# A change to a kernel

A Trainium2 kernel in raw Bass. Each change is traced through the code before it is run; then its result is given, and at the end why.

## The inputs

The reference program's inputs, by name, type and shape:

~~~text
x: float32 [16, 64, 256]
ctx_2048: float32 [16, 64, 256]
mask_BxS2_bk0: bool [16, 64]
g_xattn: float32 [2]
g_ffn: float32 [2]
L0_xattn_w: float32 [256]
L0_xattn_u: float32 [256]
L0_ffn_w_gate_up: float32 [2048, 256]
L0_ffn_w_proj: float32 [256, 1024]
L1_ffn_weight: float32 [256, 256]
L1_ffn_weight_scale: float32 []
L1_ffn_bias: float32 [256]
~~~

## The kernel

This version passes the check below. Parts that the changes do not touch are left out, as marked.

~~~python
from contextlib import ExitStack
import concourse.bass as bass
from concourse import mybir
from concourse.alu_op_type import AluOpType as ALU
ACT = mybir.ActivationFunctionType
AX_X = mybir.AxisListType.X
F32 = mybir.dt.float32
BF16 = mybir.dt.bfloat16
FP16 = mybir.dt.float16
U16 = mybir.dt.uint16
U32 = mybir.dt.uint32
U8 = mybir.dt.uint8
P = 128
LN_EPS = 1e-5
# ... lines 15 to 21 stand in the diff
FP8_MAX = 448.0
FP8_SCALE_MIN = 1e-7
# ... lines 24 to 26 left out
def gated_blocks(nc, x, ctx_in, mask, g_xattn, g_ffn, w_decay, u_bonus, w_gate_up, w_proj,
                 w_lin, w_lin_scale, b_lin, out):
    B, T, C = x.shape
    H = w_proj.shape[1]
    NTOK = B * T
    TILES = NTOK // P
    CHUNKS = 2
    TPC = TILES // CHUNKS
    CT = TPC * P
    BPC = B // CHUNKS
    CH = C // P
    HT = H // P
    RG = 4
    PAIRS = 6
    UNITS = 2 * TILES
# ... lines 42 to 51 stand in the diff
    assert (C, T, H, CT) == (256, 64, 1024, 512)
    with ExitStack() as ctx:
        def sb(name, shape, dt=F32):
            return ctx.enter_context(nc.sbuf_tensor(name, shape, dt))
        def sem(name):
            return ctx.enter_context(nc.semaphore(name))
        ps = ctx.enter_context(nc.psum_tensor("ps", [P, 8, 512], F32))
        xs = sb("xs", [P, TILES, C])
        ctx_sb = sb("ctx_sb", [P, TILES, C])
        xn = sb("xn", [P, TILES, C])
        ctxT = sb("ctxT", [P, CH, NTOK])
        wgu_raw = sb("wgu_raw", [P, RG, 4, C])
        wp_raw = sb("wp_raw", [P, 2, H])
        wlin_raw = sb("wlin_raw", [P, 2, C])
        wT = sb("wT", [P, PAIRS, 1024], BF16)
        wabs = sb("wabs", [P, PAIRS, 1024], BF16)
        wscale = sb("wscale", [P, PAIRS, 1024], BF16)
        wmask = sb("wmask", [P, 2, 1024], BF16)
# ... lines 70 to 81 stand in the diff
        minus_half = sb("minus_half", [P, TPC])
        t_row = sb("t_row", [GUARD_ROWS, CT], BF16)
        ngrow = sb("ngrow", [1, C])
        ngres = sb("ngres", [1, C])
        ngres2 = sb("ngres2", [1, C], BF16)
        ngparts = sb("ngparts", [GUARD_ROWS, C], BF16)
# ... lines 88 to 92 left out
        tg = sb("tg", [P, 4])
        dec = sb("dec", [P, CH, BPC * (T + 1)])
        kv = sb("kv", [P, CHUNKS * CH, 2, BPC, T + 1])
# ... lines 96 to 100 left out
        ve = sb("ve", [P, 4, TILES])
        rstd = sb("rstd", [P, 4, TILES])
        nmean = sb("nmean", [P, TILES])
        shift = sb("shift", [P, TILES])
        xhi = sb("xhi", [P, CHUNKS, CH, CT], FP16)
        xlo = sb("xlo", [P, CHUNKS, CH, CT], FP16)
        gmax_all = sb("gmax_all", [P, 2])
# ... lines 108 to 118 left out
        neg_ident = sb("neg_ident", [P, P], FP16)
# ... lines 120 to 129 left out
        E = sb("E", [P, TILES, P])
# ... lines 131 to 147 left out
        ET = wp_raw[:, 0, :]
# ... lines 149 to 152 left out
        xq = wabs[:, 0:2, :]
# ... lines 154 to 158 left out
        in_wlin = sem("in_wlin")
        in_wu = sem("in_wu")
# ... lines 161 to 167 stand in the diff
        xleft_ps = sem("xleft_ps")
        in_gates = sem("in_gates")
# ... lines 170 to 175 left out
        spread_0 = sem("spread_0")
# ... lines 177 to 184 left out
        GV_ready = sem("GV_ready")
# ... lines 186 to 188 left out
        G_ready = sem("G_ready")
# ... lines 190 to 195 left out
        yT_ready = sem("yT_ready")
        res_ready = [sem(f"res_ready{i}") for i in range(4)]
        mv_ready = [sem(f"mv_ready{i}") for i in range(4)]
        ve_ready = sem("ve_ready")
        rstd_ready = [sem(f"rstd_ready{i}") for i in range(4)]
        xn_ready = [sem(f"xn_ready{i}") for i in range(4)]
        xn_ready_act = sem("xn_ready_act")
# ... lines 203 to 206 left out
        wT_ready = sem("wT_ready")
        wabs_ready = sem("wabs_ready")
        wsum_ps = sem("wsum_ps")
        wsc_ready = sem("wsc_ready")
        wmag_ready = sem("wmag_ready")
        wq_ready = sem("wq_ready")
        gmax_done = sem("gmax_done")
# ... lines 214 to 216 left out
        xnT_ps = sem("xnT_ps")
        xhi_ready = sem("xhi_ready")
        xlo_ready = sem("xlo_ready")
# ... lines 220 to 228 left out
        neg_ready = sem("neg_ready")
# ... lines 230 to 269 left out
        def unit(n):
            if n < 2 * TPC:
                return n % TPC, n // TPC
            return n // 2, n % 2
        def proj_at(i):
# ... lines 275 to 280 stand in the diff
        def by_half(a):
            return a.rearrange("p (c t) -> p c t", c=CH)
# ... lines 283 to 290 left out
        def _(sp):
            for n, (t0, t1) in enumerate(X_PIECES):
                sp.dma_start(xs[:, t0:t1, :], x_t[:, t0:t1, :]).then_inc(in_x[n], 16)
                if n == 1:
                    sp.dma_start(ctx_sb[:, 0:TPC, :], ctx_t[:, 0:TPC, :]).then_inc(in_ctx[0], 16)
            for g in ROW_GROUPS[:2]:
                sp.dma_start(wgu_raw[:, g, :, :], wgu_t[g]).then_inc(in_wgu[g], 16)
            sp.dma_start(ctx_sb[:, TPC:TILES, :], ctx_t[:, TPC:TILES, :]).then_inc(in_ctx[1], 16)
# ... lines 299 to 310 left out
        def _(pool):
            own = [0]
            def link(ins):
                own[0] += 1
                ins.then_inc(own_p, 1)
                pool.wait_ge(own_p, own[0])
            pool.memset(ident[:, :], 0.0).then_inc(ident_0, 1)
            pool.wait_ge(ident_0, 1)
            pool.affine_select(out=ident[:, :], in_=ident[:, :], compare_op=ALU.not_equal, fill=1.0, base=0,
                               pattern=[[-1, P]], channel_multiplier=1).then_inc(ident_ready, 1)
            pool.memset(minus_half[:, :], -0.5)
            pool.iota(t_row[:, :], pattern=[[0, BPC], [1, T]], base=0, channel_multiplier=0,
                      allow_small_or_imprecise_dtypes=True).then_inc(const_ready, 1)
            pool.memset(kv.rearrange("p k w b t -> p (k w b) t")[:, :, 0:1], 0.0).then_inc(edges_ready, 1)
# ... lines 325 to 338 stand in the diff
                link(pool.tensor_scalar(ve[:, stage, tiles], mv[:, stage, tiles, 1], LN_EPS, 1.0, ALU.add, ALU.mult))
                pool.tensor_tensor(rstd[:, stage, tiles], ve[:, stage, tiles], minus_half[:, 0:n],
# ... lines 341 to 356 stand in the diff
            pool.tensor_scalar(bias_g[:, :], bias_bc[:, :], tg[:, 3:4], 0.0, ALU.mult, ALU.add).then_inc(bias_ready, 1)
            def weight_part(n):
                if n == 0:
                    pool.wait_ge(wl_f, 1)
                    ins = pool.tensor_scalar(wl_parts[:, 0, :, :], wl[:, :, :], 1.0, 0.0, ALU.mult, ALU.add)
                elif n == 1:
                    ins = pool.tensor_tensor(wl_res[:, 0, :, :], wl[:, :, :], wl_parts[:, 0, :, :], ALU.subtract)
                elif n == 2:
                    ins = pool.tensor_scalar(wl_parts[:, 1, :, :], wl_res[:, 0, :, :], 1.0, 0.0, ALU.mult, ALU.add)
                else:
                    ins = pool.tensor_tensor(wl_parts[:, 2, :, :], wl_res[:, 0, :, :], wl_parts[:, 1, :, :], ALU.subtract)
                ins.then_inc(wl_ready, 1)
            def mean_square(q):
                first, n = PARTS[q]
                tiles = slice(first, first + n)
                pool.wait_ge(sq_ready, 2 * (first + n))
                link(pool.tensor_tensor(msum[:, tiles], ssq[:, 0, tiles], ssq[:, 1, tiles], ALU.add))
                link(pool.tensor_scalar(msq[:, tiles], msum[:, tiles], 1.0 / H, rms_eps[:, 0:1], ALU.mult, ALU.add))
# ... lines 375 to 381 stand in the diff
                weight_part(n)
            mean_square(0)
            power(2, 0, 4, 2)
            mean_square(1)
            power(2, 4, 2, 3)
# ... lines 387 to 400 left out
        def _(act):
# ... lines 402 to 406 left out
            act.preload_act_table_set("exp_and_others")
            act.wait_ge(gates_ps, 1)
            act.activation(tg[:, :], ps[:, 6, 0:4], ACT.Tanh).then_inc(tg_ready, 1)
# ... lines 410 to 416 stand in the diff
                act.activation(dec[:, c, :], dec_ones[:, :], ACT.Copy, scale=decay[:, c:c + 1]).then_inc(dec_ready, 1)
            def front_values(h):
                for c in range(CH):
                    act.wait_ge(vT_ready, CH * h + c + 1)
                    act.activation(ctxT[:, c, h * CT:(h + 1) * CT], ps[:, 2 + c, :], ACT.Copy).then_inc(ctxT_ready, 1)
            def front_keys(h):
                if h == 0:
                    act.wait_ge(edges_ready, 1)
                for c in range(CH):
                    k = CH * h + c
                    kps = ps[:, c, :].rearrange("p (b t) -> p b t", t=T)
                    act.wait_ge(kT_ready, k + 1)
                    act.activation(kv[:, k, 0, :, 1:T + 1], kps, ACT.Exp).then_inc(G_ready, 1)
            def invert(k):
                act.wait_ge(den_ready, k + 1)
                act.activation(den[:, k, :], den[:, k, :], ACT.Ln).then_inc(ln_den, 1)
# ... lines 433 to 439 stand in the diff
                ins.then_inc(xn_ready_act, 1)
            def weights_in(p):
                act.wait_ge(wT_ps, p + 1)
                act.activation(wT[:, p, :], ps[:, 4 + 2 * (p % 2):6 + 2 * (p % 2), :].rearrange("p a b -> p (a b)"), ACT.Copy).then_inc(wT_ready, 1)
            def rest_in(n):
                p = QUANT_ORDER[n]
# ... lines 446 to 459 stand in the diff
            weights_in(1)
# ... lines 461 to 476 stand in the diff
                act.wait_ge(gate_ps, n + 1)
                if n >= 2:
# ... lines 479 to 484 left out
            def h_high(n):
                act.wait_ge(hT_ps, n + 1)
                act.activation(hhi[:, n % 2, :], ps[:, 3, :], ACT.Copy).then_inc(hhi_ready, 1)
            def h_low(n):
                act.wait_ge(left_ps, n + 1)
                act.activation(hlo[:, n % 2, :], ps[:, 3, :], ACT.Copy).then_inc(hlo_ready, 1)
# ... lines 491 to 495 left out
            def channels_in(out, q, ps_sem, done):
                first, n = PARTS[q]
                for k, bank in enumerate(SPACE[q]):
# ... lines 499 to 501 left out
                    act.activation(out[:, :, t0:t0 + m * P],
                                   ps[:, bank, 0:CH * m * P].rearrange("p (c t) -> p c t", c=CH), ACT.Copy).then_inc(done, 1)
# ... lines 504 to 510 left out
            def attn_in(q):
                first, n = PARTS[q]
                act.wait_ge(ET_ps, q + 1)
                act.activation(ET[:, first * P:(first + n) * P], ps[:, SPACE[q][-1], 0:n * P], ACT.Copy).then_inc(ET_ready, 1)
            for n in range(UNITS):
# ... lines 516 to 528 left out
                if n == 5:
                    act.preload_act_table_set("natural_log_exp_and_others")
                    invert(2)
# ... lines 532 to 540 stand in the diff
            h_high(UNITS - 1)
            h_low(UNITS - 1)
            act.preload_act_table_set("natural_log_exp_and_others")
# ... lines 544 to 548 left out
            channels_in(qT, 3, qT_ps, qT_ready)
            attn_in(1)
# ... lines 551 to 557 stand in the diff
            channels_in(xn3T, 2, xn3T_ps, xn3T_ready)
            channels_in(xn3T, 3, xn3T_ps, xn3T_ready)
            act.wait_ge(xn3T_ready, 5)
            act.wait_ge(finv_ready, 1)
            def over_scale(out, k, done):
                act.activation(out, xn3T[:, :, 2 * k * P:2 * (k + 1) * P], ACT.Copy,
# ... lines 564 to 568 left out
            for k in range(4):
                act.wait_ge(lin_ps, k + 1)
                act.activation(res[:, 2 * k:2 * k + 2, :].rearrange("p i c -> p (i c)"), ps[:, LAST_BANK[k], :], ACT.Copy).then_inc(fin_ready, 1)
        @block.tensor
        def _(pe):
# ... lines 574 to 582 left out
            def front_keys(h):
                pe.wait_ge(xn_ready[0], h + 1)
# ... lines 585 to 587 left out
                for c in range(CH):
                    if h > 0:
                        pe.wait_ge(G_ready, CH * (h - 1) + c + 1)
# ... lines 591 to 593 left out
                    mm = pe.matmul(ps[:, c, :], ngparts[0:GUARD_ROWS, c * P:(c + 1) * P], t_row[0:GUARD_ROWS, :],
                                   start=False, stop=True, skip_group_check=True)
                    mm.then_inc(kT_ready, 1)
            def weight_transposes(p):
# ... lines 598 to 604 left out
                bank = 4 + 2 * (p % 2)
                for a in range(2):
                    for i in range(4):
# ... lines 608 to 612 left out
                        t = pe.transpose(ps[:, bank + a, i * P:(i + 1) * P], src, ident[:, :])
                t.then_inc(wT_ps, 1)
            def weight_sums(p):
# ... lines 616 to 629 stand in the diff
                if n == 0:
                    pe.wait_ge(wT_ready, PAIRS)
                    pe.wait_ge(spread_ready, 1)
# ... lines 633 to 653 stand in the diff
                pe.wait_ge(amax_ready, 1)
                pe.transpose(ps[:, 7, 0:P], amax1[:, :].broadcast_to([P, P]), ident[:, :]).then_inc(aspread_ps, 1)
            def y_back(h):
                pe.wait_ge(y_ready, CH * (h + 1))
                if h == 0:
                    pe.wait_ge(ctxT_ready, CHUNKS * CH)
                else:
                    pe.wait_ge(rest_ready, PAIRS)
                    pe.wait_ge(wl_f, 1)
                for i in range(TPC):
                    for c in range(CH):
                        o = (i % 2) * C + c * P
# ... lines 666 to 691 stand in the diff
                for k, bank in enumerate(SPACE[q]):
                    for c in range(CH):
                        for i in range(m):
                            o = (c * m + i) * P
                            t = pe.transpose(ps[:, bank, o:o + P], xn[:, first + 2 * k + i, c * P:(c + 1) * P], ident[:, :])
                    t.then_inc(ready, 1)
            def products(n, up):
                i, f = unit(n)
                h, o = i // TPC, (i % TPC) * P
                bank = 1 + n % 2 if up else 0
                for c in range(CH):
                    w = wT[:, 2 * f + up, c * 512:(c + 1) * 512]
                    pe.matmul(ps[:, bank, :], xhi[:, h, c, o:o + P], w, start=(c == 0), stop=False)
                    mm = pe.matmul(ps[:, bank, :], xlo[:, h, c, o:o + P], w, start=False, stop=(c == CH - 1))
                return mm
# ... lines 707 to 718 stand in the diff
            def up(n):
                if n == 0:
                    pe.wait_ge(wq_ready, WQ_UP[0])
                if n == TPC:
# ... lines 723 to 734 left out
            def h_left(n):
                pe.wait_ge(hhi_ready, n + 1)
                pe.matmul(ps[:, 3, :], neg_ident[:, :], hhi[:, n % 2, :], start=False, stop=True,
                          skip_group_check=True).then_inc(left_ps, 1)
            def project(n):
                i, f = unit(n)
                if n == 0:
                    pe.wait_ge(gmax_done, 1)
                    pe.wait_ge(wT_ready, PAIRS)
# ... lines 744 to 746 left out
                if n == 8:
                    pe.wait_ge(res_ready[2], 1)
                if n == 12:
                    pe.wait_ge(res_ready[2], 2)
# ... lines 751 to 753 left out
                for j in range(4):
                    for part, first in ((hhi, True), (hlo, False)):
                        mm = pe.matmul(proj_at(i), part[:, n % 2, j * P:(j + 1) * P],
# ... lines 757 to 759 left out
                if f == 1:
                    mm.then_inc(proj_ps, 1)
            def scores(q):
                first, n = PARTS[q]
                pe.wait_ge(qT_ready, sum(len(SPACE[r]) for r in range(q + 1)))
                for i in range(n):
                    for s in range(2):
                        r = (first + i) * P + 64 * s
                        for c in range(CH):
                            mm = pe.matmul(ps[64 * s:64 * s + 64, SPACE[q][0], i * T:(i + 1) * T],
                                           qT[:, c, r:r + 64], ctxT[:, c, r:r + 64],
                                           start=(c == 0), stop=(c == CH - 1))
                mm.then_inc(sc_ps, 1)
# ... lines 773 to 779 left out
            def attend(q):
                first, n = PARTS[q]
                pe.wait_ge(ET_ready, q + 1)
                for i in range(n):
                    mm = pe.matmul(part_tile(q, i), ET[:, (first + i) * P:(first + i + 1) * P],
                                   ctx_sb[:, first + i, :], start=True, stop=True)
                mm.then_inc(att_ps, 1)
            def linear_weight():
                pe.wait_ge(in_wlin, 16)
                pe.wait_ge(rest_ready, PAIRS)
# ... lines 790 to 794 left out
            def residual_back(k):
                pe.wait_ge(res_ready[3], (1, 1, 2, 4)[k])
# ... lines 797 to 803 left out
                for i in range(2):
                    pe.matmul(ps[:, LAST_BANK[k], i * C:(i + 1) * C], ident[:, :], bias_g[:, :], start=(i == 0), stop=False,
                              skip_group_check=True)
                for i in range(2):
                    pe.matmul(ps[:, LAST_BANK[k], i * C:(i + 1) * C], ident[:, :], res[:, 2 * k + i, :], start=False, stop=False,
                              skip_group_check=True)
            def keep_warm(n, bank, data):
# ... lines 811 to 817 stand in the diff
                t = pe.transpose(ps[:, 5, 2 * c:2 * c + 2], wu_row[0:2, c * P:(c + 1) * P], ident[0:2, 0:2])
            t.then_inc(wu_ps, 1)
            pe.wait_ge(in_gates, 48)
# ... lines 821 to 826 stand in the diff
            pe.wait_ge(tg_ready, 2)
            weight_transposes(0)
            weight_transposes(1)
            front_values(1)
# ... lines 831 to 844 stand in the diff
            keep_warm(WARM_FFN, 0, wabs)
            for n in range(UNITS + 2):
# ... lines 847 to 861 left out
                if n == 4:
                    linear_weight()
# ... lines 864 to 870 stand in the diff
                    scores(0)
                if n == 16:
# ... lines 873 to 898 left out
            for k in range(4):
                pe.wait_ge(xq_ready[k == 3], 1 if k == 3 else k + 1)
                for i in range(2):
                    n = 2 * k + i
                    for c in range(CH):
                        for part in range(3):
                            mm = pe.matmul(ps[:, LAST_BANK[k], i * C:(i + 1) * C], xq[:, c, n * P:(n + 1) * P],
                                           wl_parts[:, part, c, :], start=False, stop=(c == CH - 1 and part == 2),
                                           skip_group_check=True)
                mm.then_inc(lin_ps, 1)
        @block.vector
        def _(dve):
            own = [0]
            def step(ins):
                own[0] += 1
                ins.then_inc(own_v, 1)
                return own[0]
            def after(count):
                dve.wait_ge(own_v, count)
            def ln_stats(stage, first, n):
                last = None
                for i in range(first, first + n):
                    if stage == 0 and (i, i + 2) in X_PIECES:
                        dve.wait_ge(in_x[i // 2], 16)
                    now = step(dve.bn_stats(stats[:, i, :], res[:, i, :]))
                    if i > first:
                        after(last)
                        step(dve.bn_aggr(mv[:, stage, i - 1, :], stats[:, i - 1, :]))
                    last = now
                after(last)
                dve.bn_aggr(mv[:, stage, first + n - 1, :], stats[:, first + n - 1, :]).then_inc(mv_ready[stage], 1)
            def ln_apply(stage, first, n, count):
                dve.wait_ge(mv_ready[stage], count)
                dve.wait_ge(rstd_ready[stage], count)
                for i in range(first, first + n):
# ... lines 934 to 948 stand in the diff
                scan.then_inc(scan_ready, 1)
            def wkv_bonus(k):
                c = k % CH
                dve.wait_ge(scan_ready, k + 1)
                for w in range(2):
                    ins = dve.scalar_tensor_tensor(out=ratio[:, w, k, :].rearrange("p (b t) -> p b t", t=T),
                                                   in0=kv[:, k, w, :, 1:T + 1], scalar=gain[:, c:c + 1],
# ... lines 956 to 962 stand in the diff
                dve.wait_ge(inv_ready, k + 1)
                dve.tensor_tensor(y[:, k, :], y[:, k, :], den[:, k, :], ALU.mult).then_inc(y_ready, 1)
            def residual(stage, first, n, src, coef, count):
                for i in range(n):
                    ins = dve.scalar_tensor_tensor(out=res[:, first + i, :], in0=src(i),
                                                   scalar=coef(first + i), in1=res[:, first + i, :],
# ... lines 969 to 990 stand in the diff
                dve.wait_ge(wmag_ready, n + 1)
                dve.scalar_tensor_tensor(out=wT[:, p, :].bitcast(U32), in0=wT[:, p, :].bitcast(U32), scalar=sign_bits[:, 0:1],
                                         in1=wmask[:, b, :].bitcast(U32), op0=ALU.bitwise_and,
                                         op1=ALU.bitwise_or).then_inc(wq_ready, 1)
            def quant_here_0(p):
                n = QUANT_ORDER.index(p)
                b = n % 2
                dve.wait_ge(rest_ready, n + 1)
                if n >= 2:
                    dve.wait_ge(wq_ready, n - 1)
                dve.tensor_tensor(wsign[:, b, :], wscale[:, p, :], wabs[:, p, :], ALU.is_lt).then_inc(own_mask, 1)
                dve.tensor_tensor(wmask[:, b, :], wabs[:, p, :], wscale[:, p, :], ALU.add).then_inc(own_mask, 1)
            def quant_here_1(p):
                n = QUANT_ORDER.index(p)
                b = n % 2
                dve.wait_ge(own_mask, 2 * n + 2)
                dve.tensor_tensor(wmask[:, b, :], wmask[:, b, :], wsign[:, b, :], ALU.mult).then_inc(wmag_ready, 1)
            def quant_here(p):
                quant_here_0(p)
                quant_here_1(p)
            def ffn_mul(n):
# ... lines 1012 to 1017 left out
                dve.scalar_tensor_tensor(out=hbuf[:, b, :], in0=ps[:, 1 + b, :], scalar=pscale[:, 0:1],
                                         in1=sil[:, b, :], op0=ALU.mult, op1=ALU.mult).then_inc(h_ready, 1)
# ... lines 1020 to 1023 left out
            def softmax_in(q):
                first, n = PARTS[q]
                tiles = slice(first, first + n)
                dve.wait_ge(sc_ps, q + 1)
                dve.scalar_tensor_tensor(out=sc[:, tiles, :].rearrange("p i m -> p (i m)"), in0=ps[:, SPACE[q][0], 0:n * T],
                                         scalar=float(C) ** -0.5,
                                         in1=mask_add[:, tiles, :].rearrange("p i m -> p (i m)"),
                                         op0=ALU.mult, op1=ALU.add).then_inc(sc_read, 1)
# ... lines 1032 to 1036 left out
            def softmax_out(q):
                first, n = PARTS[q]
                tiles = slice(first, first + n)
# ... lines 1040 to 1044 left out
            def attn_out(q):
                first, n = PARTS[q]
                dve.wait_ge(att_ps, q + 1)
                residual(3, first, n, lambda j: part_tile(q, j), lambda i: scoef[:, i:i + 1], q + 1)
            def part_stats(stage, q):
                ln_stats(stage, *PARTS[q])
            def part_apply(stage, q):
                ln_apply(stage, *PARTS[q], q + 1)
# ... lines 1053 to 1059 stand in the diff
                                              AX_X, ALU.max, apply_absolute_value=True))
            dve.memset(sign_bits[:, :], 0x80008000)
            dve.memset(ngparts[:, :], 0.0).then_inc(guard_rows, 1)
            dve.memset(group_sum[:, :, :], 0.0).then_inc(group_0, 1)
# ... lines 1064 to 1081 stand in the diff
                after(step(dve.reciprocal(prod[:, :], pexp[:, :])))
                after(step(dve.tensor_scalar(pscale[:, :], prod[:, :], 0.25, None, ALU.mult)))
                dve.tensor_scalar(rms_eps[:, :], pscale[:, :], pscale[:, 0:1], RMS_EPS, ALU.mult, ALU.mult)
            ln_stats(0, 0, TPC)
# ... lines 1086 to 1091 left out
            dve.tensor_scalar(ngrow[:, :], wu_row[0:1, :], -1.0, 0.0, ALU.mult, ALU.min).then_inc(guard_rows, 1)
# ... lines 1093 to 1107 left out
            ln_stats(0, TPC, TPC)
            ln_apply(0, 0, TPC, 1)
            ln_apply(0, TPC, TPC, 2)
            wkv(0)
# ... lines 1112 to 1149 stand in the diff
                    quant_sign(5)
                if n == 5:
# ... lines 1152 to 1161 stand in the diff
                    ffn_out(0, 2, 0, 1)
                    ln_stats(2, 0, 2)
                if n == 10:
                    ffn_out(2, 2, 0, 2)
                    ln_stats(2, 2, 2)
# ... lines 1167 to 1202 left out
            dve.tensor_reduce(amax1[:, :], amax[:, :], AX_X, ALU.max).then_inc(amax_ready, 1)
            dve.wait_ge(aspread_ps, 1)
            dve.tensor_reduce(amax_all[:, :], ps[:, 7, 0:P], AX_X, ALU.max).then_inc(amax_done, 1)
# ... lines 1206 to 1260 left out
~~~

## The check

Each version is built for the chip and then run in the instruction-level simulator with its race detector on. The run must end, and the outputs must be finite and agree with the reference within bounds. A version can fail by a data race, a semaphore race, a deadlock, NaN or inf, wrong values, a read of memory that it has not written, or a refusal by the build. The simulator fills memory that was never written with NaN and refuses most reads of bytes that still belong to an earlier tile.

## Change 1, to the kernel above

~~~diff
--- before.py
+++ after.py
@@ -15,7 +15,7 @@
 RMS_EPS = 2.0 ** -23
 GROUP = 64
 SCALE_MIN = 1e-8
-WARM_UP = 32
+WARM_UP = 10
 WARM_FFN = 8
 WARM_LAST = 10
 BONUS_CAP = 60.0
@@ -42,10 +42,15 @@
     PARTS = [(0, 4), (4, 2), (6, 1), (7, 1)]
     SPACE = [(6, 7), (4,), (5,), (0,)]
     LAST_BANK = [1, 2, 3, 6]
+    X_PARTS = [(0, 2), (2, 2), (4, 2), (6, 2)]
     XN_BANKS = [(2, 3), (6, 7)]
     GU_PAIRS = 4
     QUANT_ORDER = [0, 1, 4, 2, 3, 5]
-    SCALE_ROWS = 16
+    SCALE_ROWS = 24
+    SCALE_ROW = [0, 8, 4, 12, 16, 20]
+    BLOCKS = SCALE_ROWS // 2
+    WARM_FRONT = 10
+    WARM_ROWS = 16
     GUARD_ROWS = 65
     X_PIECES = [(0, 2), (2, 4), (4, 8)]
     WQ_GATE, WQ_UP, WQ_PROJ = [1, 4], [2, 5], [3, 6]
@@ -70,12 +75,11 @@
         wsign = sb("wsign", [P, 2, 1024], BF16)
         ident = sb("ident", [P, P])
         sign_bits = sb("sign_bits", [P, 1], U32)
-        group_sum = sb("group_sum", [P, 8, SCALE_ROWS], BF16)
-        group_spread = sb("group_spread", [SCALE_ROWS, 8, P], BF16)
+        group_sum = sb("group_sum", [P, BLOCKS, SCALE_ROWS], BF16)
+        group_spread = sb("group_spread", [SCALE_ROWS, BLOCKS, P], BF16)
         neg_bf = sb("neg_bf", [P, P], BF16)
-        scales = sb("scales", [SCALE_ROWS, 2, 512], BF16)
-        scale_max = sb("scale_max", [8, 2])
-        scale_tops = sb("scale_tops", [P, 8])
+        scales = sb("scales", [SCALE_ROWS, 512], BF16)
+        scale_max = sb("scale_max", [16, 1])
         wu_row = sb("wu_row", [2, C])
         gate_row = sb("gate_row", [1, 5])
         dec_ones = sb("dec_ones", [P, BPC * (T + 1)])
@@ -161,7 +165,7 @@
         wu_ps = sem("wu_ps")
         gates_ps = sem("gates_ps")
         scale_max_ready = sem("scale_max_ready")
-        tops_ready = sem("tops_ready")
+        shift_ready = sem("shift_ready")
         spread_ready = sem("spread_ready")
         rest_ps = sem("rest_ps")
         rest_ready = sem("rest_ready")
@@ -275,6 +279,8 @@
             bank = (4, 4, 5, 5, 4, 4, 5, 0)[i]
             o = 0 if i >= 6 else (i % 2) * C
             return ps[:, bank, o:o + C]
+        def xn_bank(k):
+            return ps[:, XN_BANKS[k // 2][k % 2], :].rearrange("p (c t) -> p c t", c=CH)
         def part_tile(q, j):
             o = (j % 2) * C
             return ps[:, SPACE[q][j // 2], o:o + C]
@@ -325,14 +331,21 @@
             pool.memset(dec_ones[:, :], 1.0).then_inc(dec_0, 1)
             pool.wait_ge(dec_0, 1)
             pool.memset(dec_ones.rearrange("p (b t) -> p b t", t=T + 1)[:, :, 0:1], 0.0).then_inc(dec_0, 1)
+            pool.memset(group_spread[:, :, :], 0.0).then_inc(spread_0, 1)
+            pool.wait_ge(spread_0, 1)
+            spread = group_spread.rearrange("m k (s c) -> m k s c", s=2)
+            pool.affine_select(out=spread, in_=spread, compare_op=ALU.not_equal, fill=1.0, base=0,
+                               pattern=[[-2, BLOCKS], [-1, 2], [0, 64]], channel_multiplier=1).then_inc(spread_ready, 1)
             def power_and_shift(stage, first, n, count):
                 tiles = slice(first, first + n)
                 pool.wait_ge(mv_ready[stage], count)
                 link(pool.tensor_scalar(ve[:, stage, tiles], mv[:, stage, tiles, 1], LN_EPS, 1.0, ALU.add, ALU.mult))
-                link(pool.tensor_tensor(rstd[:, stage, tiles], ve[:, stage, tiles], minus_half[:, 0:n], ALU.pow))
+                pool.tensor_tensor(rstd[:, stage, tiles], ve[:, stage, tiles], minus_half[:, 0:n],
+                                   ALU.pow).then_inc(rstd_ready[stage], 1)
                 link(pool.tensor_scalar(nmean[:, tiles], mv[:, stage, tiles, 0], -1.0, 0.0, ALU.mult, ALU.add))
+                pool.wait_ge(rstd_ready[stage], count)
                 pool.tensor_tensor(shift[:, tiles], nmean[:, tiles], rstd[:, stage, tiles],
-                                   ALU.mult).then_inc(rstd_ready[stage], 1)
+                                   ALU.mult).then_inc(shift_ready, 1)
             def power(stage, first, n, count):
                 tiles = slice(first, first + n)
                 pool.wait_ge(mv_ready[stage], count)
@@ -341,16 +354,11 @@
                                    ALU.pow).then_inc(rstd_ready[stage], 1)
             power(0, 0, TPC, 1)
             power(0, TPC, TPC, 2)
-            pool.memset(group_spread[:, :, :], 0.0).then_inc(spread_0, 1)
-            pool.wait_ge(spread_0, 1)
-            spread = group_spread.rearrange("m k (s c) -> m k s c", s=2)
-            pool.affine_select(out=spread, in_=spread, compare_op=ALU.not_equal, fill=1.0, base=0,
-                               pattern=[[-2, 8], [-1, 2], [0, 64]], channel_multiplier=1).then_inc(spread_ready, 1)
-            pool.memset(E[:, :, :], 0.0)
+            power_and_shift(1, 0, TPC, 1)
             pool.wait_ge(in_mask, 32)
             link(pool.tensor_scalar(mask_f[:, :, :], mask_u8[:, :, :], 1.0, 0.0, ALU.mult, ALU.add))
             pool.tensor_scalar(mask_add[:, :, :], mask_f[:, :, :], -1.0, MASKED, ALU.add, ALU.mult).then_inc(const_ready, 1)
-            power_and_shift(1, 0, TPC, 1)
+            pool.memset(E[:, :, :], 0.0)
             pool.wait_ge(tg_ready, 2)
             pool.tensor_tensor(wls_tg[:, :], wls[:, :], tg[:, 3:4], ALU.mult).then_inc(wls_ready, 1)
             pool.wait_ge(in_bias, 16)
@@ -375,7 +383,8 @@
                 link(pool.tensor_tensor(rinv[:, tiles], msq[:, tiles], minus_half[:, 0:n], ALU.pow))
                 pool.tensor_scalar(rcoef[:, tiles], rinv[:, tiles], tg[:, 2:3], 0.0, ALU.mult,
                                    ALU.add).then_inc(rms_ready, 1)
-            power_and_shift(1, TPC, TPC, 2)
+            power(1, 4, 2, 2)
+            power(1, 6, 2, 3)
             for n in range(4):
                 if n > 0:
                     pool.wait_ge(wl_ready, n)
@@ -410,7 +419,6 @@
             act.activation(wls[:, :], ps[:, 6, 4:5], ACT.Copy).then_inc(tg_ready, 1)
             act.wait_ge(cols_ready, 2)
             act.activation(exp_out[:, :], exp_in[:, :], ACT.Exp).then_inc(decay_exp, 1)
-            act.preload_act_table_set("natural_log_exp_and_others")
             act.wait_ge(dec_0, 2)
             act.wait_ge(decay_exp, 1)
             for c in range(CH):
@@ -433,7 +441,7 @@
                 act.wait_ge(ln_den, k + 1)
                 act.activation(den[:, k, :], den[:, k, :], ACT.Exp, scale=-1.0).then_inc(inv_ready, 1)
             def ln_apply(stage, first, n, count):
-                act.wait_ge(rstd_ready[stage], count)
+                act.wait_ge(shift_ready, count)
                 for i in range(first, first + n):
                     ins = act.activation(xn[:, i, :], res[:, i, :], ACT.Identity, scale=rstd[:, stage, i:i + 1],
                                          bias=shift[:, i:i + 1])
@@ -446,14 +454,14 @@
                 act.wait_ge(rest_ps, n + 1)
                 act.activation(wscale[:, p, :].rearrange("p (a b) -> p a b", a=2), ps[:, 6:8, :],
                                ACT.Copy).then_inc(rest_ready, 1)
-            def xn_high(h):
-                for c in range(CH):
-                    act.wait_ge(xnT_ps, CH * h + c + 1)
-                    act.activation(xhi[:, h, c, :], ps[:, XN_BANKS[h][c], :], ACT.Copy).then_inc(xhi_ready, 1)
-            def xn_low(h):
-                for c in range(CH):
-                    act.wait_ge(xleft_ps, CH * h + c + 1)
-                    act.activation(xlo[:, h, c, :], ps[:, XN_BANKS[h][c], :], ACT.Copy).then_inc(xlo_ready, 1)
+            def xn_high(k):
+                h, o = X_PARTS[k][0] // TPC, (X_PARTS[k][0] % TPC) * P
+                act.wait_ge(xnT_ps, k + 1)
+                act.activation(xhi[:, h, :, o:o + 2 * P], xn_bank(k), ACT.Copy).then_inc(xhi_ready, 1)
+            def xn_low(k):
+                h, o = X_PARTS[k][0] // TPC, (X_PARTS[k][0] % TPC) * P
+                act.wait_ge(xleft_ps, k + 1)
+                act.activation(xlo[:, h, :, o:o + 2 * P], xn_bank(k), ACT.Copy).then_inc(xlo_ready, 1)
             front_values(0)
             front_keys(0)
             weights_in(0)
@@ -461,16 +469,19 @@
             front_values(1)
             front_keys(1)
             weights_in(2)
+            act.preload_act_table_set("natural_log_exp_and_others")
             invert(0)
             weights_in(3)
             weights_in(4)
+            weights_in(5)
             invert(1)
-            weights_in(5)
             rest_in(0)
             rest_in(1)
             ln_apply(1, 0, TPC // 2, 1)
             xn_high(0)
+            xn_high(1)
             xn_low(0)
+            xn_low(1)
             rest_in(2)
             act.preload_act_table_set("silu_and_others")
             def silu(n):
@@ -532,9 +543,11 @@
                     invert(3)
                     act.preload_act_table_set("silu_and_others")
                 if n == 7:
-                    ln_apply(1, TPC, TPC // 2, 2)
-                    xn_high(1)
-                    xn_low(1)
+                    xn_high(2)
+                    xn_low(2)
+                if n == 8:
+                    xn_high(3)
+                    xn_low(3)
                 if n == 13:
                     channels_in(qT, 0, qT_ps, qT_ready)
             square(UNITS - 1)
@@ -551,7 +564,7 @@
             softmax_exp(2)
             attn_in(2)
             softmax_exp(3)
-            ln_apply(3, 0, 4, 1)
+            ln_apply(3, 0, 4, 2)
             attn_in(3)
             channels_in(xn3T, 0, xn3T_ps, xn3T_ready)
             channels_in(xn3T, 1, xn3T_ps, xn3T_ready)
@@ -616,14 +629,11 @@
                 if p == 0:
                     pe.wait_ge(wT_ready, PAIRS)
                     pe.wait_ge(group_ready, 2)
-                if p == 2:
-                    pe.wait_ge(rest_ready, 2)
                 pe.wait_ge(wabs_ready, p + 1)
-                rows = 8 if p < 2 else SCALE_ROWS
                 for a in range(2):
-                    k = 2 * (p % 2 if p < 2 else p - 2) + a
-                    mm = pe.matmul(ps[0:rows, 6, :], group_sum[:, k, 0:rows], wabs[:, p, a * 512:(a + 1) * 512],
-                                   start=(k == 0), stop=(2 * k + 2 == rows), skip_group_check=True)
+                    mm = pe.matmul(ps[0:SCALE_ROWS, 6, :], group_sum[:, SCALE_ROW[p] // 2 + a, :],
+                                   wabs[:, p, a * 512:(a + 1) * 512], start=(p == 0 and a == 0),
+                                   stop=(p == PAIRS - 1 and a == 1), skip_group_check=True)
                 mm.then_inc(wsum_ps, 1)
             def weight_rest(n):
                 p = QUANT_ORDER[n]
@@ -633,21 +643,17 @@
                     pe.wait_ge(neg_ready, 2)
                 else:
                     pe.wait_ge(rest_ready, n)
-                pe.wait_ge(wsc_ready, 1 if p < 2 else 2)
+                pe.wait_ge(wsc_ready, 1)
                 pe.wait_ge(wabs_ready, p + 1)
-                rows = 8 if p < 2 else SCALE_ROWS
                 for a in range(2):
-                    k = 2 * (p if p < 2 else p - 2) + a
                     bank = 6 + a
-                    pe.matmul(ps[:, bank, :], group_spread[0:rows, k, :], scales[0:rows, int(p >= 2), :],
+                    pe.matmul(ps[:, bank, :], group_spread[:, SCALE_ROW[p] // 2 + a, :], scales[:, :],
                               start=True, stop=False)
                     mm = pe.matmul(ps[:, bank, :], neg_bf[:, :], wabs[:, p, a * 512:(a + 1) * 512], start=False, stop=True)
                 mm.then_inc(rest_ps, 1)
             def spread_scales():
-                pe.wait_ge(wsc_ready, 2)
                 pe.wait_ge(scale_max_ready, 1)
-                for n in range(2):
-                    t = pe.transpose(ps[:, 4, 8 * n:8 * n + 8], scale_max[0:8, n:n + 1].broadcast_to([8, P]), ident[0:8, 0:8])
+                t = pe.transpose(ps[:, 4, 0:16], scale_max[:, :].broadcast_to([16, P]), ident[0:16, 0:16])
                 t.then_inc(gspread_ps, 1)
             def spread_greatest():
                 pe.wait_ge(xn3T_ready, 2)
@@ -666,26 +672,32 @@
                         t = pe.transpose(ps[:, XN_BANKS[h][i // 2], o:o + P], y[:, CH * h + c, i * P:(i + 1) * P], ident[:, :])
                     if i % 2:
                         t.then_inc(yT_ready, 1)
-            def ffn_in(h):
-                pe.wait_ge(res_ready[1], h + 1)
-                pe.wait_ge(xn_ready_act, h + 1)
-                pe.wait_ge(xn_ready[1], h + 1)
+            def ffn_in(k):
+                first, n = X_PARTS[k]
+                bank = XN_BANKS[k // 2][k % 2]
+                pe.wait_ge(res_ready[1], (1, 1, 2, 3)[k])
+                if k == 0:
+                    pe.wait_ge(xn_ready_act, 1)
+                else:
+                    pe.wait_ge(xn_ready[1], k)
                 for c in range(CH):
-                    for i in range(TPC):
-                        t = pe.matmul(ps[:, XN_BANKS[h][c], i * P:(i + 1) * P],
-                                      xn[:, h * TPC + i, c * P:(c + 1) * P], ident[:, :],
-                                      start=(i == 0), stop=False, is_transpose=True, skip_group_check=True)
-                    t.then_inc(xnT_ps, 1)
-                for c in range(CH):
-                    pe.wait_ge(xhi_ready, CH * h + c + 1)
-                    pe.matmul(ps[:, XN_BANKS[h][c], :], neg_ident[:, :], xhi[:, h, c, :], start=False, stop=True,
-                              skip_group_check=True).then_inc(xleft_ps, 1)
+                    for i in range(n):
+                        o = (c * n + i) * P
+                        t = pe.matmul(ps[:, bank, o:o + P], xn[:, first + i, c * P:(c + 1) * P], ident[:, :],
+                                      start=(c == 0 and i == 0), stop=False, is_transpose=True, skip_group_check=True)
+                t.then_inc(xnT_ps, 1)
+            def ffn_in_left(k):
+                first, n = X_PARTS[k]
+                h, o = first // TPC, (first % TPC) * P
+                pe.wait_ge(xhi_ready, k + 1)
+                pe.matmul(xn_bank(k), neg_ident[:, :], xhi[:, h, :, o:o + n * P], start=False, stop=True,
+                          skip_group_check=True).then_inc(xleft_ps, 1)
             def channel_major(stage, q, ready):
                 first, n = PARTS[q]
                 if stage == 2:
                     pe.wait_ge(xn_ready[2], q + 1)
                 elif q == 0:
-                    pe.wait_ge(xn_ready_act, 3)
+                    pe.wait_ge(xn_ready_act, 2)
                 else:
                     pe.wait_ge(xn_ready[3], q)
                 m = min(2, n)
@@ -707,12 +719,14 @@
             def gate(n):
                 if n == 0:
                     pe.wait_ge(G_ready, CHUNKS * CH)
-                    pe.wait_ge(xlo_ready, CH)
+                    pe.wait_ge(xlo_ready, 2)
                     pe.wait_ge(wq_ready, WQ_GATE[0])
                 if n == TPC:
                     pe.wait_ge(wq_ready, WQ_GATE[1])
                 if n == 2 * TPC:
-                    pe.wait_ge(xlo_ready, 2 * CH)
+                    pe.wait_ge(xlo_ready, 3)
+                if n == 3 * TPC:
+                    pe.wait_ge(xlo_ready, 4)
                 if n >= 1:
                     pe.wait_ge(sil_ready, n)
                 products(n, 0).then_inc(gate_ps, 1)
@@ -811,7 +825,7 @@
                 for _ in range(n):
                     pe.matmul(ps[:, bank, :], neg_bf[:, :], data[:, 0, 0:512], start=True, stop=True)
             pe.wait_ge(ident_ready, 1)
-            for _ in range(WARM_UP):
+            for _ in range(WARM_ROWS):
                 pe.transpose(ps[:, 7, 0:P], ident[:, :], ident[:, :])
             pe.wait_ge(in_wu, 32)
             for c in range(CH):
@@ -821,6 +835,8 @@
             for j in range(5):
                 t = pe.transpose(ps[:, 6, j:j + 1], gate_row[0:1, j:j + 1].broadcast_to([1, P]), ident[0:1, 0:1])
             t.then_inc(gates_ps, 1)
+            for _ in range(WARM_UP):
+                pe.transpose(ps[:, 7, 0:P], ident[:, :], ident[:, :])
             front_values(0)
             front_keys(0)
             pe.wait_ge(cols_ready, 2)
@@ -831,14 +847,22 @@
             front_keys(1)
             for p in range(2, PAIRS):
                 weight_transposes(p)
-            weight_sums(0)
-            weight_sums(1)
+            pe.wait_ge(neg_ready, 2)
+            pe.wait_ge(wabs_ready, 1)
+            pe.wait_ge(G_ready, CHUNKS * CH)
+            keep_warm(WARM_FRONT, 0, wabs)
+            for p in range(3):
+                weight_sums(p)
             y_back(0)
+            for p in range(3, PAIRS):
+                weight_sums(p)
             weight_rest(0)
             weight_rest(1)
-            for p in range(2, PAIRS):
-                weight_sums(p)
+            keep_warm(WARM_FRONT, 0, wabs)
             ffn_in(0)
+            ffn_in(1)
+            ffn_in_left(0)
+            ffn_in_left(1)
             weight_rest(2)
             spread_scales()
             pe.wait_ge(G_ready, CHUNKS * CH)
@@ -864,7 +888,11 @@
                 if n == 6:
                     y_back(1)
                 if n == 7:
-                    ffn_in(1)
+                    ffn_in(2)
+                    ffn_in_left(2)
+                if n == 8:
+                    ffn_in(3)
+                    ffn_in_left(3)
                 if n == 12:
                     channel_major(2, 0, qT_ps)
                 if n == 14:
@@ -934,15 +962,17 @@
                     ins = dve.tensor_scalar(xn[:, i, :], res[:, i, :], mv[:, stage, i, 0:1], rstd[:, stage, i:i + 1],
                                             ALU.subtract, ALU.mult)
                 ins.then_inc(xn_ready[stage], 1)
-            def wkv_sums(k):
+            def wkv_product(k):
                 h, c = k // CH, k % CH
                 v = ctxT[:, c, h * CT:(h + 1) * CT].rearrange("p (b t) -> p b t", t=T)
                 dve.wait_ge(ctxT_ready, k + 1)
                 dve.wait_ge(G_ready, k + 1)
-                gv = step(dve.tensor_tensor(kv[:, k, 1, :, 1:T + 1], kv[:, k, 0, :, 1:T + 1], v, ALU.mult))
+                dve.tensor_tensor(kv[:, k, 1, :, 1:T + 1], kv[:, k, 0, :, 1:T + 1], v, ALU.mult).then_inc(GV_ready, 1)
+            def wkv_scan(k):
+                c = k % CH
                 if k < CH:
                     dve.wait_ge(dec_ready, c + 1)
-                after(gv)
+                dve.wait_ge(GV_ready, k + 1)
                 for w in range(2):
                     scan = dve.tensor_tensor_scan(sums[:, k, w, :, :].rearrange("p b t -> p (b t)"), dec[:, c, :],
                                                   kv[:, k, w, :, :].rearrange("p b t -> p (b t)"), 0.0, ALU.mult, ALU.add)
@@ -956,7 +986,8 @@
                                                    in1=sums[:, k, w, :, 0:T], op0=ALU.mult, op1=ALU.add)
                     ins.then_inc(den_ready if w == 0 else Rv_ready, 1)
             def wkv(k):
-                wkv_sums(k)
+                wkv_product(k)
+                wkv_scan(k)
                 wkv_bonus(k)
             def wkv_out(k):
                 dve.wait_ge(Rv_ready, k + 1)
@@ -969,22 +1000,24 @@
                                                    op0=ALU.mult, op1=ALU.add)
                 ins.then_inc(res_ready[stage], 1)
                 dve.wait_ge(res_ready[stage], count)
-            def mix_out(h):
+            def mix_out():
                 dve.wait_ge(tg_ready, 1)
-                dve.wait_ge(yT_ready, 2 * h + 2)
-                residual(1, h * TPC, TPC, lambda i: ps[:, XN_BANKS[h][i // 2], (i % 2) * C:(i % 2 + 1) * C], lambda i: tg[:, 0:1], h + 1)
+                dve.wait_ge(yT_ready, 2)
+                residual(1, 0, TPC, lambda i: ps[:, XN_BANKS[0][i // 2], (i % 2) * C:(i % 2 + 1) * C], lambda i: tg[:, 0:1], 1)
+            def mix_pair(k):
+                dve.wait_ge(yT_ready, k + 1)
+                residual(1, 2 * k, 2, lambda i: ps[:, XN_BANKS[1][k - 2], i * C:(i + 1) * C], lambda i: tg[:, 0:1], k)
             def weights_abs(p):
                 dve.wait_ge(wT_ready, p + 1)
                 dve.tensor_scalar(wabs[:, p, :].bitcast(U16), wT[:, p, :].bitcast(U16), 0x7FFF, None,
                                   ALU.bitwise_and).then_inc(wabs_ready, 1)
-            def weights_scale(stage):
-                rows = (8, SCALE_ROWS)[stage]
-                dve.wait_ge(wsum_ps, (2, PAIRS)[stage])
-                dve.tensor_scalar(scales[0:rows, stage, :], ps[0:rows, 6, :], 1.0 / GROUP, SCALE_MIN,
+            def weights_scale():
+                dve.wait_ge(wsum_ps, PAIRS)
+                dve.tensor_scalar(scales[:, :], ps[0:SCALE_ROWS, 6, :], 1.0 / GROUP, SCALE_MIN,
                                   ALU.mult, ALU.max).then_inc(wsc_ready, 1)
             def greatest_scales():
-                dve.wait_ge(wsc_ready, 2)
-                dve.tensor_reduce(scale_max[:, :], scales[0:8, :, :], AX_X, ALU.max).then_inc(scale_max_ready, 1)
+                dve.wait_ge(wsc_ready, 1)
+                dve.tensor_reduce(scale_max[:, :], scales[0:16, :], AX_X, ALU.max).then_inc(scale_max_ready, 1)
             def quant_sign(p):
                 n = QUANT_ORDER.index(p)
                 b = n % 2
@@ -1053,7 +1086,7 @@
             def greatest(q):
                 first, n = PARTS[q]
                 if q == 0:
-                    dve.wait_ge(xn_ready_act, 3)
+                    dve.wait_ge(xn_ready_act, 2)
                 else:
                     dve.wait_ge(xn_ready[3], q)
                 return step(dve.tensor_reduce(amax[:, q:q + 1], xn[:, first:first + n, :].rearrange("p i c -> p (i c)"),
@@ -1064,18 +1097,16 @@
             dve.wait_ge(group_0, 1)
             diagonal = group_sum.rearrange("p k m -> p (k m)")
             for s in range(2):
-                dve.memset(diagonal[64 * s:64 * s + 64, s:s + 7 * (SCALE_ROWS + 2) + 1:SCALE_ROWS + 2],
+                dve.memset(diagonal[64 * s:64 * s + 64, s:s + (BLOCKS - 1) * (SCALE_ROWS + 2) + 1:SCALE_ROWS + 2],
                            1.0).then_inc(group_ready, 1)
             dve.wait_ge(ident_ready, 1)
             dve.tensor_scalar(neg_ident[:, :], ident[:, :], -1.0, None, ALU.mult).then_inc(neg_ready, 1)
             dve.tensor_scalar(neg_bf[:, :], ident[:, :], -1.0, None, ALU.mult).then_inc(neg_ready, 1)
             def power_of_two():
                 dve.wait_ge(gspread_ps, 1)
-                dve.tensor_copy(scale_tops[:, :], ps[:, 4, 0:8]).then_inc(tops_ready, 1)
-                dve.wait_ge(tops_ready, 1)
-                dve.tensor_tensor(scale_tops[:, :], scale_tops[:, :], ps[:, 4, 8:16], ALU.max).then_inc(gmax_done, 1)
+                dve.tensor_reduce(gmax_all[:, :], ps[:, 4, 0:16].rearrange("p (g n) -> p g n", g=2), AX_X,
+                                  ALU.max).then_inc(gmax_done, 1)
                 dve.wait_ge(gmax_done, 1)
-                after(step(dve.tensor_reduce(gmax_all[:, :], scale_tops.rearrange("p (g n) -> p g n", g=2), AX_X, ALU.max)))
                 after(step(dve.tensor_tensor(prod[:, :], gmax_all[:, 0:1], gmax_all[:, 1:2], ALU.mult)))
                 after(step(dve.tensor_scalar(pexp[:, :].bitcast(mybir.dt.uint32), prod[:, :].bitcast(mybir.dt.uint32),
                                              0x7F800000, None, ALU.bitwise_and)))
@@ -1112,38 +1143,39 @@
             weights_abs(0)
             wkv(1)
             weights_abs(1)
+            weights_abs(2)
             wkv_out(0)
-            weights_abs(2)
+            weights_abs(3)
+            weights_abs(4)
             wkv_out(1)
-            for p in range(3, PAIRS):
-                weights_abs(p)
-            weights_scale(0)
-            mix_out(0)
+            weights_abs(5)
+            wkv_product(2)
+            mix_out()
             ln_stats(1, 0, TPC)
-            quant_here_0(0)
+            weights_scale()
+            greatest_scales()
             ln_apply(1, TPC // 2, TPC // 2, 1)
-            quant_here_1(0)
+            quant_here(0)
             quant_sign(0)
-            weights_scale(1)
-            greatest_scales()
             quant_here(1)
             quant_sign(1)
             power_of_two()
-            quant_here(4)
-            quant_sign(4)
+            wkv_scan(2)
             for n in range(UNITS):
                 ffn_mul(n)
                 if n == 0:
+                    quant_here(4)
+                    quant_sign(4)
+                if n == 1:
                     quant_here(2)
                     quant_sign(2)
-                if n == 1:
+                if n == 2:
                     quant_here(3)
                     quant_sign(3)
-                if n == 2:
-                    wkv_sums(2)
+                    wkv_bonus(2)
                 if n == 3:
-                    wkv_bonus(2)
-                    wkv_sums(3)
+                    wkv_product(3)
+                    wkv_scan(3)
                 if n == 4:
                     wkv_bonus(3)
                     quant_here(5)
@@ -1152,10 +1184,13 @@
                     wkv_out(2)
                     wkv_out(3)
                 if n == 6:
-                    mix_out(1)
-                    ln_stats(1, TPC, TPC)
+                    mix_pair(2)
+                    ln_stats(1, 4, 2)
+                    mix_pair(3)
+                    ln_stats(1, 6, 2)
                 if n == 7:
-                    ln_apply(1, TPC + TPC // 2, TPC // 2, 2)
+                    ln_apply(1, 4, 2, 2)
+                    ln_apply(1, 6, 2, 3)
                     dve.wait_ge(const_ready, 2)
                     dve.tensor_reduce(valid[:, :], mask_f[:, :, :], AX_X, ALU.max)
                 if n == 8:
~~~

### Trace

1. Hunks in order.
- Constants: `WARM_UP` 32 to 10; new `X_PARTS`, `SCALE_ROWS = 24`, `SCALE_ROW`, `BLOCKS = 12`, `WARM_FRONT`, `WARM_ROWS`.
- Buffers: `group_sum` [P,12,24], `group_spread` [24,12,P], `scales` [24,512], `scale_max` [16,1]; `scale_tops` gone.
- Semaphore `shift_ready` replaces `tops_ready`; helper `xn_bank`.
- Pool: the spread build moves up, `power_and_shift` signals twice, `memset(E)` moves down, the second half of stage 1 becomes two `power` calls.
- Activation: table preload moves; `ln_apply` waits `shift_ready`; `xn_high/xn_low` per pair; `weights_in(5)` before `invert(1)`.
- PE: one sum group in bank 6; one spread transpose into bank 4; `ffn_in` per pair in banks 2, 3, 6, 7; extra warming in banks 7 and 0; new order.
- DVE: `wkv_sums` split; `mix_pair`; one `weights_scale`; shorter `power_of_two`; new order.

2. Is the diagonal right? `diagonal[..., s:s + 11*26 + 1:26]` visits k*26+s, which is block k, column 2k+s, for k = 0..11. For s=1 the last index is 287 of 288. The spread selects m = 2k+s over 12 blocks and 24 rows. `SCALE_ROW[p] // 2 + a` gives p0: 0,1; p1: 4,5; p2: 2,3; p3: 6,7; p4: 8,9; p5: 10,11. Every block is used once, so every row is written.

3. Do six accumulating weight groups share bank 6 safely? Only p=0, a=0 has `start`. All twelve matmuls write the same 24 partitions and 512 columns of one quadrant. The Trainium skill's PSUM page says the first flag clears the bank and quadrant bits and later matmuls add where the bits are set. `y_back(0)`, which falls between, writes banks 2 and 3 only. The earlier wT(5) data in bank 6 is guarded by `wait_ge(wT_ready, PAIRS)`. `weights_scale` waits `wsum_ps` 6, and `weight_rest(0)` waits `wsc_ready` 1 before overwriting bank 6. `scales` is fully written by then.

4. Does the maximum keep its meaning? Rows 0..7 hold p0 and p2 (the gate weights); rows 8..15 hold p1 and p3 (up). The old code took the elementwise maximum of (p0|p1) with (p2|p3), then reduced groups of four: the same two sets. The transpose input is [16,128], the identity 16x16, the output 128x16. The DVE reduction of the [P,2,8] view gives `gmax_all` [P,2], and `gmax_done` 1 is waited before `prod`. `project(0)` reuses bank 4 only after `gmax_done`, now incremented by the last PSUM reader. Closed.

5. Pool and stage 1. `rstd_ready[1]` becomes 1 (`power_and_shift`), 2 and 3 (`power`); `mv_ready[1]` becomes 1, 2, 3 from `ln_stats` of 4, 2, 2 tiles. In `power_and_shift`, the shift product waits both `own_p` through `link(nmean)` and `rstd_ready[stage]`. `shift_ready` is 1 for stage 1 and 2 for stage 3, matching `ln_apply(1, ..., 1)` and `ln_apply(3, 0, 4, 2)`. `xn_ready_act` now has two increments, and both stage-3 waits became 2. The stage-3 Pool call is left out, but Activation already read `shift` there, so the function serves it.

6. Does the early `power_and_shift(1, 0, TPC, 1)` block Pool on something it must itself supply? It needs `mix_out`, hence `y_back(0)`, hence keys, values, `dec`, and DVE waits. The spread, `dec_ones`, edges and both stage-0 `power` calls precede it. The mask, `wls_tg` and bias work behind it is used by linear weight, softmax and the end; the printed `const_ready` 2 wait is at DVE n=7. No cycle in the printed lines.

7. Is `memset(E)` still ordered before the writers of E? Its old cover was `const_ready` 2, which now comes before it. Later Pool increments remain: `wls_ready`, `bias_ready`, then `power(2, 0, 4, 2)` on `rstd_ready[2]`. DVE `ln_apply(2)` waits the last of these, its output feeds `channel_major(2)`, then `scores`, `softmax_in` and only then the exponentials. E is a single-engine memset and the exponentials are partition-wise. The GPSIMD page warns that a next Pool instruction may start on one core while others still write; the `link` waits between follow completion of later instructions on all cores, each core having finished its earlier share. The chain closes.

8. Pairs through PSUM. `ffn_in(0)` and `(1)` wait `res_ready[1]` 1, set after `mix_out` has read banks 2 and 3. `ffn_in(2)` waits 2, after `mix_pair(2)` read bank 6; `ffn_in(3)` waits 3, after bank 7. `yT_ready` is 3 and 4 for the pairs, matching `k + 1`. `ffn_in(1)` waits `xn_ready[1]` 1 (tiles 2, 3 by DVE), `(0)` waits `xn_ready_act` 1 (tiles 0, 1), `(2)` and `(3)` wait 2 and 3.

9. Layout: o = (c*2+i)*128 covers 512 columns, matching `xn_bank`'s (c t). Only the first transpose clears the bits; the other three land on clear columns and overwrite. The fp32 transpose sets bits, so the negated fp16 product subtracts. `xhi[:, h, :, o:o+256]` has shape [128,2,256] on both sides; o is 0, 256, 0, 256.

10. Consumers: `gate(0)` waits `xlo_ready` 2 (tiles 0..3). n=8 is tile 4 and waits 3; n=12 is tile 6 and waits 4. Bank 2, reused by `up(1)`, and bank 3 are covered by the first wait. Banks 6 and 7 at n=12: `gate(10)` already needs the silu of n=9, which Activation issues after `xn_low(3)` at n=8. Its exact place in the PE loop is left out, but by n=12 this holds.

11. Can the order deadlock? Before the loop, DVE: `weights_abs(2)` needs `wT_ready` 3, which precedes `invert(0)`; `weights_abs(4)` needs only `den_ready` 1 behind it; `wkv_out(1)` needs `invert(1)`, behind `weights_in(5)`, which needs PE transposes issued before any sum. PE then waits `wabs_ready` 3, `y_ready` 2, `wabs_ready` 6: DVE supplies them in that order. `weights_scale` follows `mix_out`, whose `yT_ready` 2 comes before sums 3..5. `power_of_two` needs `weight_rest(2)` and `ffn_in_left(1)`, supplied by Activation's `rest_in(1)`, `xn_high(1)` and DVE's earlier `ln_apply`. Closed.

12. In the loop, `quant_sign(4)` comes after `ffn_mul(0)`; `project(0)` needs it. p=2 at n=1 reaches `wq_ready` 4 before `gate(4)`; p=3 at n=2 reaches 5 before `up(4)`. The order 0,1,4,2,3,5 equals `QUANT_ORDER`. For n=8, `ffn_in(3)` needs `xn_ready[1]` 3 from DVE n=7, and `ffn_in_left(3)` needs Activation n=8, as `ffn_in_left(2)` needs Activation n=7.

13. WKV: products run 0,1,2,3 and scans wait `GV_ready` k+1; bonus waits `scan_ready`. `GV_ready` was already declared; any other use is left out. Any aliases of `sums` are left out too. Product 2 waits `G_ready` and `ctxT_ready` 3, both early.

14. Warming: bank 0 is written after `G_ready` 4, with `neg_ready` 2 and `wabs_ready` 1 waited, so both operands exist. Bank 7 warm-up follows the gate transposes in bank 6 and has no reader. The moved table preload precedes `invert(0)`; the functions before it are Tanh, Exp and Copy, which `exp_and_others` has. Buffer growth is a few hundred bytes per partition.

15. No fault is found. The riskiest new access is `ffn_in(3)` writing bank 7 right after the mix read, closed by `pe.wait_ge(res_ready[1], (1, 1, 2, 3)[k])`; next is the moved `memset(E)`, closed through `rstd_ready[2]`. Remaining doubt lies in left-out aliases and loop positions. The forecast is a pass.

Verdict before the run: it passes the check (chance of passing: 80 in 100).

### Result

The version passed the check.

## Why change 1 passed

A near version failed with a data race:

~~~text
RaceCondition: Single-core race (core 0)
READ(wabs) without proper synchronization with prior op WRITE(wabs) which is DVE instruction #47, but this READ is only synchronized with DVE instructions through #45.
Prior Instruction I-1527 : DVE TensorScalarPtr wait:S[wT_ready]>=1 out=[dt.uint16@wabs_set:[[6144, 128], [1, 1024]]] in=[dt.uint16@wT_set:[[6144, 128], [1, 1024]], 32767] op0=AluOpType.bitwise_and reverse0=False op1=AluOpType.bypass reverse1=False apply_transpose=False is_tensor_scalar_addr=False is_scalar_tensor_tensor=False is_tensor_tensor_scan=False negate_second_output=False  update:S[wabs_ready]++1
[cut]
~~~

From that version to this one:

~~~diff
--- before.py
+++ after.py
@@ -698,5 +698,5 @@
                     pe.wait_ge(xn_ready[2], q + 1)
                 elif q == 0:
-                    pe.wait_ge(xn_ready_act, 3)
+                    pe.wait_ge(xn_ready_act, 2)
                 else:
                     pe.wait_ge(xn_ready[3], q)
@@ -849,4 +849,5 @@
                 weight_transposes(p)
             pe.wait_ge(neg_ready, 2)
+            pe.wait_ge(wabs_ready, 1)
             pe.wait_ge(G_ready, CHUNKS * CH)
             keep_warm(WARM_FRONT, 0, wabs)
@@ -1086,5 +1087,5 @@
                 first, n = PARTS[q]
                 if q == 0:
-                    dve.wait_ge(xn_ready_act, 3)
+                    dve.wait_ge(xn_ready_act, 2)
                 else:
                     dve.wait_ge(xn_ready[3], q)
~~~

The new warm-up burst `keep_warm(WARM_FRONT, 0, wabs)` was the easiest place to break. Each of its matmuls reads `data[:, 0, 0:512]`, which is `wabs` for p = 0. DVE writes those bytes in `weights_abs(0)`. The other two waits in front do not cover that write: `neg_ready` 2 comes from DVE setup, and `G_ready` 4 comes from Activation's key exponentials, which do not wait on `weights_abs(0)`. `pe.wait_ge(wabs_ready, 1)` does, since `wabs_ready` is incremented by that very instruction.

The near version lacked that line. Its message names I-1527, a DVE write of `wabs_set` waiting on `wT_ready`>=1, with `update:S[wabs_ready]++1`. That is `weights_abs(0)`. The reader is cut off; it is likely the first warming matmul. The rule comes from the message: a read must be synchronized with the DVE write, and this one reached only through #45 while the write is #47.

The near version also waited for `xn_ready_act` 3, while the printed Activation calls give two increments, one for stage 1 and one for stage 3. That would leave PE and DVE waiting (not run; the race was reported first). Both waits are 2 here.

The remaining regrouping holds by counts: twelve scale blocks, each used once, and `res_ready[1]` waits of 1, 1, 2, 3.

The trace in hindsight. The forecast was right. Step 14 decided it: it listed `wabs_ready` 1 beside `neg_ready` 2 and `G_ready` 4 before the bank 0 burst, though step 15 ranked `ffn_in(3)` and `memset(E)` as riskier. Step 5 closed the other near fault by counting two increments of `xn_ready_act`. Recounted: last diagonal index 1 + 11*26 = 287 of 288; `wq_ready` 4 after p = 2 and 5 after p = 3; net buffer growth about 284 bytes per partition. Steps 5, 7, 10 and 13 leaned on left-out lines: the stage-3 Pool call, the calls around E, the loop positions and any aliases of `sums`. The pass settles these for the checker only; the Q7 ordering of E on the chip stays with the step 7 argument.

To carry over. When a change adds a warm-up matmul whose result nobody reads, check that its operands still have a wait that covers their own writer. When it removes a call that increments a shared semaphore, recount every later wait on that semaphore.
